# A change to a kernel

A Trainium2 kernel in Tile for eight cores. Each change is traced through the code before it is run; then its result is given, and at the end why.

## The inputs

From the reference program:

~~~python
kernel_name = 'mk_seq_postln_d1_jaxref_r4_3ed2c7'
~~~

The reference program's inputs, by name, type and shape, before any split over the cores:

~~~text
L0_attn_x: bfloat16 [8, 1024, 512]
L0_attn_Wq: bfloat16 [512, 512]
L0_attn_bq: bfloat16 [512]
L0_attn_Wk: bfloat16 [512, 512]
L0_attn_bk: bfloat16 [512]
L0_attn_Wv: bfloat16 [512, 512]
L0_attn_bv: bfloat16 [512]
L0_attn_Wo: bfloat16 [512, 512]
L0_attn_bo: bfloat16 [512]
L0_ffn_gate_w: bfloat16 [1408, 512]
L0_ffn_up_w: bfloat16 [1408, 512]
L0_ffn_down_w: bfloat16 [512, 1408]
L0_ffn_gate_s: bfloat16 [1408]
L0_ffn_up_s: bfloat16 [1408]
L0_ffn_down_s: bfloat16 [512]
~~~

## The kernel

This version passes the check below.

~~~python
import ml_dtypes
import numpy as np
from concourse import bass, mybir
BF = mybir.dt.bfloat16
F32 = mybir.dt.float32
ACT = mybir.ActivationFunctionType
OP = mybir.AluOpType
AX = mybir.AxisListType
P = 128
NEG = -1.0e30
def input_shard_spec():
    cores = ("core_a", "core_b", "hbm")
    return {
        "L0_attn_x": (cores, None, None),
        "L0_attn_Wv": (cores, None),
        "L0_attn_Wo": (cores, None),
        "L0_ffn_gate_w": (cores, None),
        "L0_ffn_up_w": (cores, None),
        "L0_ffn_down_w": (cores, None),
        "L0_ffn_gate_s": (cores,),
        "L0_ffn_up_s": (cores,),
        "L0_ffn_down_s": (cores,),
    }
def _consts():
    ident = np.eye(P, dtype=np.float32)
    mask_l = np.zeros((P, P), np.float32)
    mask_r = np.zeros((P, 512), np.float32)
    tok = (np.arange(P) // 16) % 2
    key = (np.arange(512) // 16) % 2
    for r in range(2):
        mask_l[r] = tok == r
        mask_r[r] = np.where(key != r, NEG, 0.0)
    bf = ml_dtypes.bfloat16
    return np.concatenate([ident, -ident], axis=1).astype(bf), np.concatenate([mask_l, mask_r], axis=1).astype(bf)
def kernel(tc, ins, outs):
    nc = tc.nc
    from contextlib import ExitStack
    x = ins["L0_attn_x"][0]
    out = outs[0]
    groups = [list(range(8))]
    NT = 8
    with ExitStack() as ctx:
        keep = ctx.enter_context(tc.sbuf_pool(name="keep", bufs=1))
        psa = ctx.enter_context(tc.psum_pool(name="psa", bufs=2))
        pss = ctx.enter_context(tc.psum_pool(name="pss", bufs=2))
        psf = ctx.enter_context(tc.psum_pool(name="psf", bufs=4))
        mid = ctx.enter_context(tc.sbuf_pool(name="mid", bufs=4))
        early_ctx = ExitStack()
        early = early_ctx.enter_context(tc.sbuf_pool(name="early", bufs=1))
        ident_np, mask_np = _consts()
        ident_t = keep.tile([P, 2 * P], BF, name="ident_t")
        nc.sync.dma_start(ident_t[:], nc.inline_tensor(ident_np, name="ident_c")[:])
        ident = ident_t[:, 0:128]
        neg_ident = ident_t[:, 128:256]
        xn = early.tile([P, 8, 512], BF, name="xn")
        xv = x.rearrange("(j p) e -> p j e", p=P)
        wn = {k: early.tile([P, 4, 512], BF, name="n_" + k) for k in "qk"}
        def load_wn(k):
            nc.sync.dma_start(out=wn[k][:], in_=ins["L0_attn_W" + k].rearrange("(j p) e -> p j e", p=P))
        for q in range(4):
            if q == 2:
                load_wn("q")
            nc.sync.dma_start(out=xn[:, 2 * q : 2 * q + 2, :], in_=xv[:, 2 * q : 2 * q + 2, :])
        sm = early.tile([48, 4, 32], BF, name="sm")
        for k, nm in enumerate(("L0_attn_bq", "L0_attn_bk", "L0_attn_bv")):
            nc.sync.dma_start(
                out=sm[16 * k : 16 * k + 16],
                in_=ins[nm][:].rearrange("(h d) -> h d", d=32).unsqueeze(1).to_broadcast([16, 4, 32]),
            )
        load_wn("k")
        von = early.tile([P, 512], BF, name="von")
        nc.sync.dma_start(out=von[0:64], in_=ins["L0_attn_Wv"][:, :])
        nc.sync.dma_start(out=von[64:128], in_=ins["L0_attn_Wo"][:, :])
        gun = early.tile([P, 3, 512], BF, name="gun")
        gus = early.tile([P, 3], BF, name="gus")
        nc.vector.memset(gun[32:64, 2, :], 0.0)
        nc.vector.memset(gus[32:64, 2:3], 0.0)
        for q, nm in enumerate(("gate", "up")):
            w, sv = ins[f"L0_ffn_{nm}_w"], ins[f"L0_ffn_{nm}_s"][:].unsqueeze(1)
            nc.sync.dma_start(out=gun[:, q, :], in_=w[0:128, :])
            nc.sync.dma_start(out=gun[64 * q : 64 * q + 48, 2, :], in_=w[128:176, :])
            nc.sync.dma_start(out=gus[:, q : q + 1], in_=sv[0:128])
            nc.sync.dma_start(out=gus[64 * q : 64 * q + 48, 2:3], in_=sv[128:176])
        dn = early.tile([64, 1408], BF, name="dn")
        nc.sync.dma_start(out=dn[:], in_=ins["L0_ffn_down_w"][:, :])
        ds = early.tile([P, 64], BF, name="ds")
        nc.sync.dma_start(out=ds[:], in_=ins["L0_ffn_down_s"][:].unsqueeze(0).to_broadcast([P, 64]))
        mask = keep.tile([P, 640], BF, name="mask")
        nc.sync.dma_start(mask[:], nc.inline_tensor(mask_np, name="mask_c")[:])
        mask_l = mask[:, 0:128]
        mask_r = mask[:, 128:640]
        bo = early.tile([P, 512], BF, name="bo")
        nc.sync.dma_start(out=bo[:], in_=ins["L0_attn_bo"][:].unsqueeze(0).to_broadcast([P, 512]))
        xr = keep.tile([P, NT, 512], BF, name="xr")
        xrows = x.rearrange("(h i r) e -> i h r e", h=16, i=8, r=8)
        for i in range(NT):
            nc.sync.dma_start(out=xr[:, i, :], in_=xrows[i])
        halfc = keep.tile([P, 1], F32, name="halfc")
        nc.vector.memset(halfc[:], -0.5)
        qbd_f = keep.tile([P, 128, 64], F32, name="qbd_f")
        vbd_f = keep.tile([P, 128, 64], F32, name="vbd_f")
        for t in (qbd_f, vbd_f):
            for half in range(2):
                nc.gpsimd.memset(t[:, 64 * half : 64 * half + 64, :], 0.0)
        qbd = qbd_f[:].bitcast(BF)
        vbd = vbd_f[:].bitcast(BF)
        flip = [0]
        def evac(dst, src):
            flip[0] += 1
            if flip[0] % 2:
                nc.vector.tensor_copy(dst, src)
            else:
                nc.scalar.copy(dst, src)
        def gather(dst, src, pattern):
            with tc.collective(replica_groups=groups, shared_outs=[dst], sems=1) as cc:
                (recv,) = cc.sems
                inc = cc.remote_dma_broadcast_einops(dst, src, remote_sem=recv, repeat=pattern)
                cc.wait_inc(recv, inc, acquire=[dst])
        xT = early.tile([P, 4, 1024], BF, name="xT")
        for q in range(4):
            pt = psf.tile([P, 4, 256], BF, name="pt", tag="f")
            for c in range(4):
                for j in range(2):
                    nc.tensor.transpose(pt[:, c, j * 128 : j * 128 + 128], xn[:, 2 * q + j, c * 128 : c * 128 + 128], ident)
            evac(xT[:, :, 256 * q : 256 * q + 256], pt[:])
        wT = {}
        for k in "qk":
            wT[k] = early.tile([P, 4, 512], BF, name="wT" + k)
            for c2 in range(2):
                pt = psf.tile([P, 2, 512], BF, name="pt", tag="f")
                for cc_ in range(2):
                    for j in range(4):
                        c = 2 * c2 + cc_
                        nc.tensor.transpose(pt[:, cc_, j * 128 : j * 128 + 128], wn[k][:, j, c * 128 : c * 128 + 128], ident)
                evac(wT[k][:, 2 * c2 : 2 * c2 + 2, :], pt[:])
        pst = psa.tile([P, 48], BF, name="pst", tag="a")
        nc.tensor.transpose(pst[:], sm[:].rearrange("p b d -> p (b d)"), ident[0:48, 0:48])
        small = keep.tile([P, 48], F32, name="small")
        nc.vector.tensor_copy(small[:], pst[:])
        vo_src = early.tile([P, 4, 128], BF, name="vo_src")
        pt = psa.tile([P, 4, 128], BF, name="pt2", tag="a")
        for c in range(4):
            nc.tensor.transpose(pt[:, c, :], von[:, c * 128 : c * 128 + 128], ident)
        nc.vector.tensor_copy(vo_src[:], pt[:])
        vo = keep.tile([P, 8, 4, 128], BF, name="vo")
        gather(vo[:], vo_src[:], "R p e c -> S p R e c")
        q_sb = early.tile([P, 256, 16], BF, name="q_sb")
        k_sb = keep.tile([P, 256, 16], BF, name="k_sb")
        v_sb = keep.tile([P, 256, 16], BF, name="v_sb")
        proj = dict(q=q_sb, k=k_sb, v=v_sb)
        def project(k, hps):
            n = "qkv".index(k)
            for hp in hps:
                ps = psf.tile([P, 2, 256], F32, name="psqkv", tag="f")
                for hh in range(2):
                    h = 2 * hp + hh
                    for c in range(4):
                        if k == "v":
                            w = vo[:, hp, c, 32 * hh : 32 * hh + 32]
                        else:
                            w = wT[k][:, c, 32 * h : 32 * h + 32]
                        for b in range(4):
                            nc.tensor.matmul(
                                ps[32 * b : 32 * b + 32, hh, :],
                                w,
                                xT[:, c, b::4],
                                start=(c == 0),
                                stop=(c == 3),
                                tile_position=(0, 32 * b),
                            )
                dst = proj[k][:, :, 2 * hp : 2 * hp + 2].rearrange("p m h -> p h m")
                if hp % 2 == 0:
                    nc.vector.tensor_tensor(
                        dst,
                        ps[:],
                        small[:, 16 * n + 2 * hp : 16 * n + 2 * hp + 2].unsqueeze(2).to_broadcast([P, 2, 256]),
                        op=OP.add,
                    )
                else:
                    for hh in range(2):
                        h = 2 * hp + hh
                        nc.scalar.activation(
                            dst[:, hh, :], ps[:, hh, :], ACT.Identity, bias=small[:, 16 * n + h : 16 * n + h + 1]
                        )
        def spread_q(eng, half):
            for b in range(4):
                pr = slice(32 * b, 32 * b + 32)
                eng.tensor_copy(
                    qbd[pr, 64 * half : 64 * half + 64, 32 * b : 32 * b + 32],
                    q_sb[pr, 128 * half : 128 * half + 128, :].rearrange("p (g m) h -> p g (m h)", m=2),
                )
        project("q", range(8))
        spread_q(nc.vector, 0)
        spread_q(nc.gpsimd, 1)
        gun2 = early.tile([P, 3, 512], BF, name="gun2")
        gusf = early.tile([P, 3], F32, name="gusf")
        nc.vector.tensor_copy(gusf[:, 0:2], gus[:, 0:2])
        nc.vector.tensor_copy(gusf[0:112, 2:3], gus[0:112, 2:3])
        for q in range(3):
            pr = P if q < 2 else 112
            nc.vector.tensor_scalar(gun2[0:pr, q, :], gun[0:pr, q, :], gusf[0:pr, q : q + 1], None, op0=OP.mult)
        gu_src = early.tile([P, 4, 2, 176], BF, name="gu_src")
        for q in range(3):
            pr = P if q < 2 else 112
            pt = psa.tile([P, 4, 128], BF, name="pt2", tag="a")
            for c in range(4):
                nc.tensor.transpose(pt[:, c, 0:pr], gun2[0:pr, q, c * 128 : c * 128 + 128], ident[0:pr, 0:pr])
            if q < 2:
                evac(gu_src[:, :, q, 0:128], pt[:])
            else:
                for g in range(2):
                    evac(gu_src[:, :, g, 128:176], pt[:, :, 64 * g : 64 * g + 48])
        gu = keep.tile([P, 4, 2, 1408], BF, name="gu")
        gather(
            gu[:].rearrange("p e g i -> p (e g) i"),
            gu_src[:].rearrange("p e g i -> p (e g) i"),
            "R p e i -> S p e (R i)",
        )
        d_src = early.tile([P, 11, 64], BF, name="d_src")
        pt = psa.tile([P, 11, 64], BF, name="pt2", tag="a")
        for c in range(11):
            nc.tensor.transpose(pt[:, c, :], dn[:, c * 128 : c * 128 + 128], ident[0:64, 0:64])
        nc.vector.tensor_tensor(d_src[:], pt[:], ds[:].unsqueeze(1).to_broadcast([P, 11, 64]), op=OP.mult)
        dT = keep.tile([P, 8, 11, 64], BF, name="dT")
        gather(
            dT[:].rearrange("p r c h -> p r (c h)"),
            d_src[:].rearrange("p c h -> p (c h)"),
            "R p f -> S p R f",
        )
        project("k", range(8))
        for i in range(NT):
            nc.gpsimd.tensor_tensor(xr[:, i, :], xr[:, i, :], bo[:], op=OP.add)
        scale = 1.0 / np.sqrt(32.0)
        sp, mxs, probs = {}, {}, {}
        def scores(i):
            m0 = 32 * i
            s = pss.tile([P, 16, 32], F32, name="s", tag="s")
            for g in range(16):
                nc.tensor.matmul(
                    s[:, g, :],
                    qbd[:, 16 * i + g, :],
                    k_sb[:, m0 + 2 * g : m0 + 2 * g + 2, :].rearrange("p m h -> p (m h)"),
                    start=(g == 0),
                    stop=False,
                )
            nc.tensor.matmul(s[:].rearrange("p g k -> p (g k)"), mask_l, mask_r, start=False, stop=True)
            mx = mid.tile([P, 16], BF, name="mx")
            nc.vector.tensor_reduce(mx[:], s[:], axis=AX.X, op=OP.max)
            sp[i], mxs[i] = s, mx
        def softmax(i):
            s = sp[i]
            nc.tensor.matmul(
                s[:],
                neg_ident,
                mxs[i][:].unsqueeze(2).to_broadcast([P, 16, 32]),
                start=False,
                stop=True,
                skip_group_check=True,
            )
            pe = mid.tile([P, 16, 32], BF, name="pe", bufs=2)
            nc.scalar.activation(pe[:], s[:], ACT.Exp, scale=float(scale))
            sums = mid.tile([P, 16], F32, name="sums")
            nc.vector.tensor_reduce(sums[:], pe[:], axis=AX.X, op=OP.add)
            rs = mid.tile([P, 16], F32, name="rs")
            nc.vector.reciprocal(rs[:], sums[:])
            pn = mid.tile([P, 16, 32], BF, name="pn", bufs=2)
            nc.gpsimd.tensor_tensor(pn[:], pe[:], rs[:].unsqueeze(2).to_broadcast([P, 16, 32]), op=OP.mult)
            pT = mid.tile([P, 16, 32], BF, name="pT")
            probs[i] = (pn, pT)
        def probs_t(i):
            pn, pT = probs[i]
            nc.vector.transpose(pT[:].rearrange("p g k -> p (g k)"), pn[:].rearrange("p g k -> p (g k)"))
        vts = [keep.tile([P, 32, 32], BF, name=f"vt{j}") for j in range(2)]
        def spread_v(quarter, engs):
            vt = vts[quarter % 2]
            m0 = 64 * quarter
            nc.vector.transpose(
                vt[:].rearrange("p g d -> p (g d)"), v_sb[:, m0 : m0 + 64, :].rearrange("p m h -> p (m h)")
            )
            for b in range(4):
                pr = slice(32 * b, 32 * b + 32)
                engs[b].tensor_copy(vbd[pr, 32 * quarter : 32 * quarter + 32, 32 * b : 32 * b + 32], vt[pr])
        scores(0)
        scores(1)
        project("v", range(0, 2))
        softmax(0)
        project("v", range(2, 4))
        softmax(1)
        probs_t(0)
        project("v", range(4, 8))
        probs_t(1)
        spread_v(0, [nc.vector] * 4)
        scores(2)
        scores(3)
        early_ctx.close()
        late = ctx.enter_context(tc.sbuf_pool(name="late", bufs=2, reuse_waits="tile"))
        ypool = ctx.enter_context(tc.sbuf_pool(name="ypool", bufs=1, reuse_waits="tile"))
        def layernorm(dst, z, tagp):
            st = late.tile([P, 6], F32, name=tagp + "st")
            nc.vector.bn_stats(st[:], z)
            mv = late.tile([P, 2], F32, name=tagp + "mv")
            nc.vector.bn_aggr(mv[:], st[:])
            ve = late.tile([P, 3], F32, name=tagp + "ve")
            nc.vector.tensor_scalar(ve[:, 0:1], mv[:, 1:2], 1e-5, None, op0=OP.add)
            nc.gpsimd.tensor_tensor(ve[:, 1:2], ve[:, 0:1], halfc[:], op=OP.pow)
            nc.vector.tensor_scalar(ve[:, 2:3], mv[:, 0:1], ve[:, 1:2], -1.0, op0=OP.mult, op1=OP.mult)
            nc.scalar.activation(dst, z, ACT.Identity, bias=ve[:, 2:3], scale=ve[:, 1:2])
        y = ypool.tile([P, NT, 512], BF, name="y")
        yT, oTs, hds = {}, {}, {}
        def values(i):
            pT = probs[i][1]
            o = pss.tile([P, 16, 32], F32, name="o", tag="s")
            for g in range(16):
                nc.tensor.matmul(o[:, g, :], vbd[:, 16 * i + g, :], pT[:, g, :], start=True, stop=True)
            oT = late.tile([P, 4, 16, 8], BF, name="oT")
            nc.scalar.copy(
                oT[:].rearrange("p a h r -> p r a h"),
                o[:].rearrange("p g k -> p (g k)").rearrange("p (r a h) -> p r a h", r=8, a=4),
            )
            oTs[i] = oT
        def wo(i):
            oT = oTs[i]
            zp = psa.tile([P, 8, 64], F32, name="zp", tag="a")
            for a in range(4):
                nc.tensor.matmul(
                    zp[:], oT[:, a].rearrange("p h r -> p (h r)"), vo[:, :, a, 64:128], start=(a == 0), stop=(a == 3)
                )
            z = late.tile([P, 512], F32, name="z")
            nc.vector.tensor_tensor(z[:], zp[:].rearrange("p r c -> p (r c)"), xr[:, i, :], op=OP.add)
            layernorm(y[:, i, :], z[:], "a")
        def y_t(i):
            pt = psa.tile([P, 4, 128], BF, name="ypt", tag="a")
            for c in range(4):
                nc.tensor.transpose(pt[:, c, :], y[:, i, c * 128 : c * 128 + 128], ident)
            yT[i] = late.tile([P, 4, 128], BF, name="yT")
            evac(yT[i][:], pt[:])
        def gate_up(i, grp):
            if grp == 0:
                hds[i] = late.tile([P, 11, 128], BF, name="hd")
            hd = hds[i]
            i0 = 4 * grp
            n = min(4, 11 - i0)
            acc = []
            for g in range(2):
                ps = psf.tile([P, 4, 128], F32, name="gup", tag="f")
                for k in range(n):
                    ic = i0 + k
                    for e in range(4):
                        nc.tensor.matmul(
                            ps[:, k, :],
                            gu[:, e, g, ic * 128 : ic * 128 + 128],
                            yT[i][:, e, :],
                            start=(e == 0),
                            stop=(e == 3),
                        )
                acc.append(ps)
            sg = late.tile([P, 4, 128], BF, name="sg")
            nc.scalar.activation(sg[:, 0:n], acc[0][:, 0:n], ACT.Silu)
            nc.vector.tensor_tensor(hd[:, i0 : i0 + n, :], acc[1][:, 0:n], sg[:, 0:n], op=OP.mult)
        def down(i):
            hd = hds[i]
            dp = psf.tile([P, 8, 64], F32, name="dp", tag="f")
            for ic in range(11):
                nc.tensor.matmul(dp[:], hd[:, ic, :], dT[:, :, ic, :], start=(ic == 0), stop=(ic == 10))
            z2 = late.tile([P, 512], F32, name="z2")
            nc.vector.tensor_tensor(z2[:], dp[:].rearrange("p r c -> p (r c)"), y[:, i, :], op=OP.add)
            fin = late.tile([P, 512], BF, name="fin")
            layernorm(fin[:], z2[:], "b")
            if i < NT - NS:
                dst = rows[i].rearrange("R (p e) -> R p e", p=P)
                inc = cc.remote_dma_broadcast_einops(dst, fin[:], remote_sem=cc.sems[i], repeat="R p f -> S R p f")
                cc.wait_inc(cc.sems[i], inc, acquire=[dst])
                nc.sync.dma_start(
                    out=out.rearrange("R (h i r) e -> i h R (r e)", h=16, i=8, r=8)[i],
                    in_=rows[i].rearrange("R (h k) -> h R k", h=16),
                )
            else:
                dst = rows[i][:]
                inc = cc.remote_dma_broadcast_einops(dst, fin[:], remote_sem=cc.sems[i], repeat="R p f -> S p R f")
                cc.wait_inc(cc.sems[i], inc, acquire=[dst])
                orow = out.rearrange("R (h i r) e -> i R h r e", h=16, i=8, r=8)[i]
                for R in range(8):
                    eng = nc.scalar if i == NT - 1 and R % 2 else nc.sync
                    eng.dma_start(out=orow[R], in_=dst[:, R, :])
        NS = 3
        dram = ctx.enter_context(tc.tile_pool(name="dram", bufs=1, space=bass.MemoryType.DRAM))
        rows = [dram.tile([8, 65536], BF, name=f"rows{i}") for i in range(NT - NS)]
        rows += [ypool.tile([P, 8, 512], BF, name=f"srow{i}") for i in range(NS)]
        with tc.collective(replica_groups=groups, shared_outs=[t[:] for t in rows], sems=NT) as cc:
            values(0)
            values(1)
            softmax(2)
            wo(0)
            softmax(3)
            wo(1)
            probs_t(2)
            probs_t(3)
            y_t(0)
            spread_v(1, [nc.vector] * 4)
            for i in range(NT):
                if i + 2 < NT:
                    values(i + 2)
                gate_up(i, 0)
                if i + 1 < NT:
                    y_t(i + 1)
                gate_up(i, 1)
                gate_up(i, 2)
                j = 4 + 2 * i
                if j < NT:
                    scores(j)
                    scores(j + 1)
                if i + 2 < NT:
                    wo(i + 2)
                if j < NT:
                    softmax(j)
                    softmax(j + 1)
                    probs_t(j)
                    probs_t(j + 1)
                down(i)
                if i < 2:
                    spread_v(2 + i, [nc.vector, nc.vector, nc.gpsimd, nc.gpsimd])
~~~

## The check

Each version is built for the chip and then run in the instruction-level simulator with its race detector on. The run must end, and the outputs must be finite and agree with the reference within bounds. A version can fail by a data race, a semaphore race, a deadlock, NaN or inf, wrong values, a read of memory that it has not written, or a refusal by the build. The simulator fills memory that was never written with NaN and refuses most reads of bytes that still belong to an earlier tile. Tile gives a tile its slot at its first write; tiles of one tag take their slots in the order in which the code first writes them, while other ready work may be reordered; a deadlock over slots is found when the kernel is built.

## Change 1, to the kernel above

~~~diff
--- before.py
+++ after.py
@@ -32,6 +32,14 @@
         mask_r[r] = np.where(key != r, NEG, 0.0)
     bf = ml_dtypes.bfloat16
     return np.concatenate([ident, -ident], axis=1).astype(bf), np.concatenate([mask_l, mask_r], axis=1).astype(bf)
+class _InOrder:
+    def __init__(self, tc, eng):
+        self._tc, self._eng = tc, eng
+    def __getattr__(self, name):
+        f = getattr(self._eng, name)
+        def issue(*args, **kwargs):
+            return self._tc.keep_in_program_order(f(*args, **kwargs))
+        return issue
 def kernel(tc, ins, outs):
     nc = tc.nc
     from contextlib import ExitStack
@@ -148,6 +156,7 @@
         k_sb = keep.tile([P, 256, 16], BF, name="k_sb")
         v_sb = keep.tile([P, 256, 16], BF, name="v_sb")
         proj = dict(q=q_sb, k=k_sb, v=v_sb)
+        pe_, dve, act, pool = (_InOrder(tc, e) for e in (nc.tensor, nc.vector, nc.scalar, nc.gpsimd))
         def project(k, hps):
             n = "qkv".index(k)
             for hp in hps:
@@ -160,7 +169,7 @@
                         else:
                             w = wT[k][:, c, 32 * h : 32 * h + 32]
                         for b in range(4):
-                            nc.tensor.matmul(
+                            pe_.matmul(
                                 ps[32 * b : 32 * b + 32, hh, :],
                                 w,
                                 xT[:, c, b::4],
@@ -170,7 +179,7 @@
                             )
                 dst = proj[k][:, :, 2 * hp : 2 * hp + 2].rearrange("p m h -> p h m")
                 if hp % 2 == 0:
-                    nc.vector.tensor_tensor(
+                    dve.tensor_tensor(
                         dst,
                         ps[:],
                         small[:, 16 * n + 2 * hp : 16 * n + 2 * hp + 2].unsqueeze(2).to_broadcast([P, 2, 256]),
@@ -179,7 +188,7 @@
                 else:
                     for hh in range(2):
                         h = 2 * hp + hh
-                        nc.scalar.activation(
+                        act.activation(
                             dst[:, hh, :], ps[:, hh, :], ACT.Identity, bias=small[:, 16 * n + h : 16 * n + h + 1]
                         )
         def spread_q(eng, half):
@@ -190,21 +199,21 @@
                     q_sb[pr, 128 * half : 128 * half + 128, :].rearrange("p (g m) h -> p g (m h)", m=2),
                 )
         project("q", range(8))
-        spread_q(nc.vector, 0)
-        spread_q(nc.gpsimd, 1)
+        spread_q(dve, 0)
+        spread_q(pool, 1)
         gun2 = early.tile([P, 3, 512], BF, name="gun2")
         gusf = early.tile([P, 3], F32, name="gusf")
-        nc.vector.tensor_copy(gusf[:, 0:2], gus[:, 0:2])
-        nc.vector.tensor_copy(gusf[0:112, 2:3], gus[0:112, 2:3])
+        dve.tensor_copy(gusf[:, 0:2], gus[:, 0:2])
+        dve.tensor_copy(gusf[0:112, 2:3], gus[0:112, 2:3])
         for q in range(3):
             pr = P if q < 2 else 112
-            nc.vector.tensor_scalar(gun2[0:pr, q, :], gun[0:pr, q, :], gusf[0:pr, q : q + 1], None, op0=OP.mult)
+            dve.tensor_scalar(gun2[0:pr, q, :], gun[0:pr, q, :], gusf[0:pr, q : q + 1], None, op0=OP.mult)
         gu_src = early.tile([P, 4, 2, 176], BF, name="gu_src")
         for q in range(3):
             pr = P if q < 2 else 112
             pt = psa.tile([P, 4, 128], BF, name="pt2", tag="a")
             for c in range(4):
-                nc.tensor.transpose(pt[:, c, 0:pr], gun2[0:pr, q, c * 128 : c * 128 + 128], ident[0:pr, 0:pr])
+                pe_.transpose(pt[:, c, 0:pr], gun2[0:pr, q, c * 128 : c * 128 + 128], ident[0:pr, 0:pr])
             if q < 2:
                 evac(gu_src[:, :, q, 0:128], pt[:])
             else:
@@ -219,8 +228,8 @@
         d_src = early.tile([P, 11, 64], BF, name="d_src")
         pt = psa.tile([P, 11, 64], BF, name="pt2", tag="a")
         for c in range(11):
-            nc.tensor.transpose(pt[:, c, :], dn[:, c * 128 : c * 128 + 128], ident[0:64, 0:64])
-        nc.vector.tensor_tensor(d_src[:], pt[:], ds[:].unsqueeze(1).to_broadcast([P, 11, 64]), op=OP.mult)
+            pe_.transpose(pt[:, c, :], dn[:, c * 128 : c * 128 + 128], ident[0:64, 0:64])
+        dve.tensor_tensor(d_src[:], pt[:], ds[:].unsqueeze(1).to_broadcast([P, 11, 64]), op=OP.mult)
         dT = keep.tile([P, 8, 11, 64], BF, name="dT")
         gather(
             dT[:].rearrange("p r c h -> p r (c h)"),
@@ -229,27 +238,30 @@
         )
         project("k", range(8))
         for i in range(NT):
-            nc.gpsimd.tensor_tensor(xr[:, i, :], xr[:, i, :], bo[:], op=OP.add)
+            pool.tensor_tensor(xr[:, i, :], xr[:, i, :], bo[:], op=OP.add)
         scale = 1.0 / np.sqrt(32.0)
-        sp, mxs, probs = {}, {}, {}
-        def scores(i):
+        NS = 3
+        dram = ctx.enter_context(tc.tile_pool(name="dram", bufs=1, space=bass.MemoryType.DRAM))
+        rows = [dram.tile([8, 65536], BF, name=f"rows{i}") for i in range(NT - NS)]
+        smx, mxs, pes, sms, rcs, pns, pTs = ({} for _ in range(7))
+        def s_mm(i):
             m0 = 32 * i
-            s = pss.tile([P, 16, 32], F32, name="s", tag="s")
+            s = smx[i] = pss.tile([P, 16, 32], F32, name="s", tag="s")
             for g in range(16):
-                nc.tensor.matmul(
+                pe_.matmul(
                     s[:, g, :],
                     qbd[:, 16 * i + g, :],
                     k_sb[:, m0 + 2 * g : m0 + 2 * g + 2, :].rearrange("p m h -> p (m h)"),
                     start=(g == 0),
                     stop=False,
                 )
-            nc.tensor.matmul(s[:].rearrange("p g k -> p (g k)"), mask_l, mask_r, start=False, stop=True)
-            mx = mid.tile([P, 16], BF, name="mx")
-            nc.vector.tensor_reduce(mx[:], s[:], axis=AX.X, op=OP.max)
-            sp[i], mxs[i] = s, mx
-        def softmax(i):
-            s = sp[i]
-            nc.tensor.matmul(
+            pe_.matmul(s[:].rearrange("p g k -> p (g k)"), mask_l, mask_r, start=False, stop=True)
+        def s_max(i):
+            mxs[i] = mid.tile([P, 16], BF, name="mx")
+            dve.tensor_reduce(mxs[i][:], smx[i][:], axis=AX.X, op=OP.max)
+        def s_exp(i):
+            s = smx[i]
+            pe_.matmul(
                 s[:],
                 neg_ident,
                 mxs[i][:].unsqueeze(2).to_broadcast([P, 16, 32]),
@@ -257,83 +269,106 @@
                 stop=True,
                 skip_group_check=True,
             )
-            pe = mid.tile([P, 16, 32], BF, name="pe", bufs=2)
-            nc.scalar.activation(pe[:], s[:], ACT.Exp, scale=float(scale))
-            sums = mid.tile([P, 16], F32, name="sums")
-            nc.vector.tensor_reduce(sums[:], pe[:], axis=AX.X, op=OP.add)
+            pes[i] = mid.tile([P, 16, 32], BF, name="pe", bufs=2)
+            act.activation(pes[i][:], s[:], ACT.Exp, scale=float(scale))
+        def s_sum(i):
+            sms[i] = mid.tile([P, 16], F32, name="sums")
+            dve.tensor_reduce(sms[i][:], pes[i][:], axis=AX.X, op=OP.add)
+        def s_norm(i):
             rs = mid.tile([P, 16], F32, name="rs")
-            nc.vector.reciprocal(rs[:], sums[:])
-            pn = mid.tile([P, 16, 32], BF, name="pn", bufs=2)
-            nc.gpsimd.tensor_tensor(pn[:], pe[:], rs[:].unsqueeze(2).to_broadcast([P, 16, 32]), op=OP.mult)
-            pT = mid.tile([P, 16, 32], BF, name="pT")
-            probs[i] = (pn, pT)
-        def probs_t(i):
-            pn, pT = probs[i]
-            nc.vector.transpose(pT[:].rearrange("p g k -> p (g k)"), pn[:].rearrange("p g k -> p (g k)"))
+            dve.reciprocal(rs[:], sms[i][:])
+            pns[i] = mid.tile([P, 16, 32], BF, name="pn", bufs=2)
+            pool.tensor_tensor(pns[i][:], pes[i][:], rs[:].unsqueeze(2).to_broadcast([P, 16, 32]), op=OP.mult)
+        def s_t(i):
+            pTs[i] = mid.tile([P, 16, 32], BF, name="pT")
+            dve.transpose(pTs[i][:].rearrange("p g k -> p (g k)"), pns[i][:].rearrange("p g k -> p (g k)"))
         vts = [keep.tile([P, 32, 32], BF, name=f"vt{j}") for j in range(2)]
-        def spread_v(quarter, engs):
-            vt = vts[quarter % 2]
+        def v_t(quarter):
             m0 = 64 * quarter
-            nc.vector.transpose(
-                vt[:].rearrange("p g d -> p (g d)"), v_sb[:, m0 : m0 + 64, :].rearrange("p m h -> p (m h)")
+            dve.transpose(
+                vts[quarter % 2][:].rearrange("p g d -> p (g d)"),
+                v_sb[:, m0 : m0 + 64, :].rearrange("p m h -> p (m h)"),
             )
-            for b in range(4):
+        def v_spread(quarter, engs):
+            for b, e in enumerate(engs):
                 pr = slice(32 * b, 32 * b + 32)
-                engs[b].tensor_copy(vbd[pr, 32 * quarter : 32 * quarter + 32, 32 * b : 32 * b + 32], vt[pr])
-        scores(0)
-        scores(1)
+                dst = vbd[pr, 32 * quarter : 32 * quarter + 32, 32 * b : 32 * b + 32]
+                if e is act:
+                    act.copy(dst, vts[quarter % 2][pr])
+                else:
+                    e.tensor_copy(dst, vts[quarter % 2][pr])
+        s_mm(0)
+        s_max(0)
+        s_mm(1)
+        s_max(1)
         project("v", range(0, 2))
-        softmax(0)
+        s_exp(0)
+        s_sum(0)
+        s_norm(0)
         project("v", range(2, 4))
-        softmax(1)
-        probs_t(0)
-        project("v", range(4, 8))
-        probs_t(1)
-        spread_v(0, [nc.vector] * 4)
-        scores(2)
-        scores(3)
+        s_exp(1)
+        s_sum(1)
+        s_norm(1)
+        project("v", range(4, 6))
+        s_t(0)
+        project("v", range(6, 8))
+        s_t(1)
+        s_mm(2)
+        s_mm(3)
+        v_t(0)
+        v_spread(0, [dve, dve, act, pool])
+        s_max(2)
+        s_max(3)
         early_ctx.close()
         late = ctx.enter_context(tc.sbuf_pool(name="late", bufs=2, reuse_waits="tile"))
         ypool = ctx.enter_context(tc.sbuf_pool(name="ypool", bufs=1, reuse_waits="tile"))
-        def layernorm(dst, z, tagp):
+        rows += [ypool.tile([P, 8, 512], BF, name=f"srow{i}") for i in range(NS)]
+        y = ypool.tile([P, NT, 512], BF, name="y")
+        yT, os_, oTs, hds, zs, zps, pts, sgs, ups = ({} for _ in range(9))
+        def ln_stats(z, tagp):
             st = late.tile([P, 6], F32, name=tagp + "st")
-            nc.vector.bn_stats(st[:], z)
+            dve.bn_stats(st[:], z)
             mv = late.tile([P, 2], F32, name=tagp + "mv")
-            nc.vector.bn_aggr(mv[:], st[:])
+            dve.bn_aggr(mv[:], st[:])
             ve = late.tile([P, 3], F32, name=tagp + "ve")
-            nc.vector.tensor_scalar(ve[:, 0:1], mv[:, 1:2], 1e-5, None, op0=OP.add)
-            nc.gpsimd.tensor_tensor(ve[:, 1:2], ve[:, 0:1], halfc[:], op=OP.pow)
-            nc.vector.tensor_scalar(ve[:, 2:3], mv[:, 0:1], ve[:, 1:2], -1.0, op0=OP.mult, op1=OP.mult)
-            nc.scalar.activation(dst, z, ACT.Identity, bias=ve[:, 2:3], scale=ve[:, 1:2])
-        y = ypool.tile([P, NT, 512], BF, name="y")
-        yT, oTs, hds = {}, {}, {}
-        def values(i):
-            pT = probs[i][1]
-            o = pss.tile([P, 16, 32], F32, name="o", tag="s")
+            dve.tensor_scalar(ve[:, 0:1], mv[:, 1:2], 1e-5, None, op0=OP.add)
+            pool.tensor_tensor(ve[:, 1:2], ve[:, 0:1], halfc[:], op=OP.pow)
+            pool.tensor_scalar(ve[:, 2:3], mv[:, 0:1], ve[:, 1:2], -1.0, op0=OP.mult, op1=OP.mult)
+            return ve
+        def ln_apply(dst, z, ve):
+            act.activation(dst, z, ACT.Identity, bias=ve[:, 2:3], scale=ve[:, 1:2])
+        def av_mm(i):
+            o = os_[i] = pss.tile([P, 16, 32], F32, name="o", tag="s")
             for g in range(16):
-                nc.tensor.matmul(o[:, g, :], vbd[:, 16 * i + g, :], pT[:, g, :], start=True, stop=True)
-            oT = late.tile([P, 4, 16, 8], BF, name="oT")
-            nc.scalar.copy(
-                oT[:].rearrange("p a h r -> p r a h"),
-                o[:].rearrange("p g k -> p (g k)").rearrange("p (r a h) -> p r a h", r=8, a=4),
+                pe_.matmul(o[:, g, :], vbd[:, 16 * i + g, :], pTs[i][:, g, :], start=True, stop=True)
+        def av_ev(i):
+            oTs[i] = late.tile([P, 4, 16, 8], BF, name="oT")
+            act.copy(
+                oTs[i][:].rearrange("p a h r -> p r a h"),
+                os_[i][:].rearrange("p g k -> p (g k)").rearrange("p (r a h) -> p r a h", r=8, a=4),
             )
-            oTs[i] = oT
-        def wo(i):
-            oT = oTs[i]
-            zp = psa.tile([P, 8, 64], F32, name="zp", tag="a")
+        def wo_mm(i):
+            zp = zps[i] = psa.tile([P, 8, 64], F32, name="zp", tag="a")
             for a in range(4):
-                nc.tensor.matmul(
-                    zp[:], oT[:, a].rearrange("p h r -> p (h r)"), vo[:, :, a, 64:128], start=(a == 0), stop=(a == 3)
+                pe_.matmul(
+                    zp[:], oTs[i][:, a].rearrange("p h r -> p (h r)"), vo[:, :, a, 64:128], start=(a == 0), stop=(a == 3)
                 )
+        def z_stats(i):
             z = late.tile([P, 512], F32, name="z")
-            nc.vector.tensor_tensor(z[:], zp[:].rearrange("p r c -> p (r c)"), xr[:, i, :], op=OP.add)
-            layernorm(y[:, i, :], z[:], "a")
-        def y_t(i):
+            dve.tensor_tensor(z[:], zps[i][:].rearrange("p r c -> p (r c)"), xr[:, i, :], op=OP.add)
+            zs[i] = (z, ln_stats(z[:], "a"))
+        def z_norm(i):
+            z, ve = zs[i]
+            ln_apply(y[:, i, :], z[:], ve)
+        def y_t(i, eng):
             pt = psa.tile([P, 4, 128], BF, name="ypt", tag="a")
             for c in range(4):
-                nc.tensor.transpose(pt[:, c, :], y[:, i, c * 128 : c * 128 + 128], ident)
+                pe_.transpose(pt[:, c, :], y[:, i, c * 128 : c * 128 + 128], ident)
             yT[i] = late.tile([P, 4, 128], BF, name="yT")
-            evac(yT[i][:], pt[:])
+            if eng is act:
+                act.copy(yT[i][:], pt[:])
+            else:
+                eng.tensor_copy(yT[i][:], pt[:])
         def gate_up(i, grp):
             if grp == 0:
                 hds[i] = late.tile([P, 11, 128], BF, name="hd")
@@ -346,7 +381,7 @@
                 for k in range(n):
                     ic = i0 + k
                     for e in range(4):
-                        nc.tensor.matmul(
+                        pe_.matmul(
                             ps[:, k, :],
                             gu[:, e, g, ic * 128 : ic * 128 + 128],
                             yT[i][:, e, :],
@@ -355,17 +390,17 @@
                         )
                 acc.append(ps)
             sg = late.tile([P, 4, 128], BF, name="sg")
-            nc.scalar.activation(sg[:, 0:n], acc[0][:, 0:n], ACT.Silu)
-            nc.vector.tensor_tensor(hd[:, i0 : i0 + n, :], acc[1][:, 0:n], sg[:, 0:n], op=OP.mult)
+            act.activation(sg[:, 0:n], acc[0][:, 0:n], ACT.Silu)
+            dve.tensor_tensor(hd[:, i0 : i0 + n, :], acc[1][:, 0:n], sg[:, 0:n], op=OP.mult)
         def down(i):
             hd = hds[i]
             dp = psf.tile([P, 8, 64], F32, name="dp", tag="f")
             for ic in range(11):
-                nc.tensor.matmul(dp[:], hd[:, ic, :], dT[:, :, ic, :], start=(ic == 0), stop=(ic == 10))
+                pe_.matmul(dp[:], hd[:, ic, :], dT[:, :, ic, :], start=(ic == 0), stop=(ic == 10))
             z2 = late.tile([P, 512], F32, name="z2")
-            nc.vector.tensor_tensor(z2[:], dp[:].rearrange("p r c -> p (r c)"), y[:, i, :], op=OP.add)
+            dve.tensor_tensor(z2[:], dp[:].rearrange("p r c -> p (r c)"), y[:, i, :], op=OP.add)
             fin = late.tile([P, 512], BF, name="fin")
-            layernorm(fin[:], z2[:], "b")
+            ln_apply(fin[:], z2[:], ln_stats(z2[:], "b"))
             if i < NT - NS:
                 dst = rows[i].rearrange("R (p e) -> R p e", p=P)
                 inc = cc.remote_dma_broadcast_einops(dst, fin[:], remote_sem=cc.sems[i], repeat="R p f -> S R p f")
@@ -382,40 +417,59 @@
                 for R in range(8):
                     eng = nc.scalar if i == NT - 1 and R % 2 else nc.sync
                     eng.dma_start(out=orow[R], in_=dst[:, R, :])
-        NS = 3
-        dram = ctx.enter_context(tc.tile_pool(name="dram", bufs=1, space=bass.MemoryType.DRAM))
-        rows = [dram.tile([8, 65536], BF, name=f"rows{i}") for i in range(NT - NS)]
-        rows += [ypool.tile([P, 8, 512], BF, name=f"srow{i}") for i in range(NS)]
         with tc.collective(replica_groups=groups, shared_outs=[t[:] for t in rows], sems=NT) as cc:
-            values(0)
-            values(1)
-            softmax(2)
-            wo(0)
-            softmax(3)
-            wo(1)
-            probs_t(2)
-            probs_t(3)
-            y_t(0)
-            spread_v(1, [nc.vector] * 4)
+            av_mm(0)
+            av_mm(1)
+            av_ev(0)
+            av_ev(1)
+            s_exp(2)
+            s_exp(3)
+            wo_mm(0)
+            s_sum(2)
+            wo_mm(1)
+            z_stats(0)
+            s_norm(2)
+            s_sum(3)
+            s_norm(3)
+            z_norm(0)
+            z_stats(1)
+            y_t(0, dve)
+            z_norm(1)
+            v_t(1)
+            s_t(2)
+            s_t(3)
+            v_spread(1, [dve, dve, act, pool])
             for i in range(NT):
+                j = 4 + 2 * i
+                gate_up(i, 0)
                 if i + 2 < NT:
-                    values(i + 2)
-                gate_up(i, 0)
+                    av_mm(i + 2)
+                    av_ev(i + 2)
+                gate_up(i, 1)
                 if i + 1 < NT:
-                    y_t(i + 1)
-                gate_up(i, 1)
+                    y_t(i + 1, dve if i % 2 else act)
                 gate_up(i, 2)
-                j = 4 + 2 * i
                 if j < NT:
-                    scores(j)
-                    scores(j + 1)
+                    s_mm(j)
+                    s_max(j)
                 if i + 2 < NT:
-                    wo(i + 2)
+                    wo_mm(i + 2)
+                    z_stats(i + 2)
                 if j < NT:
-                    softmax(j)
-                    softmax(j + 1)
-                    probs_t(j)
-                    probs_t(j + 1)
+                    s_mm(j + 1)
+                    s_max(j + 1)
+                    s_exp(j)
+                    s_exp(j + 1)
+                    s_sum(j)
+                    s_norm(j)
+                    s_sum(j + 1)
+                    s_norm(j + 1)
+                if i + 2 < NT:
+                    z_norm(i + 2)
+                if i < 2:
+                    v_t(2 + i)
+                    v_spread(2 + i, [dve, dve, pool, pool])
+                if j < NT:
+                    s_t(j)
+                    s_t(j + 1)
                 down(i)
-                if i < 2:
-                    spread_v(2 + i, [nc.vector, nc.vector, nc.gpsimd, nc.gpsimd])
~~~

### Trace

1. The diff, in order.
 - `_InOrder` wraps an engine; each call goes through `tc.keep_in_program_order`.
 - `pe_, dve, act, pool` wrap tensor, vector, scalar and gpsimd. `project`, `spread_q`, the `gun2`/`gusf` scaling, the gate/up and down transposes and the `xr` add now use them. `evac` and the first transposes do not.
 - `NS`, `dram` and the DRAM `rows` move up, before the scores; the `srow` tiles and `y` are made after `early_ctx.close()`.
 - `scores`/`softmax`/`probs_t` split into `s_mm`, `s_max`, `s_exp`, `s_sum`, `s_norm`, `s_t`: pss tag "s", mid tags mx, pe, sums, rs, pn, pT.
 - `spread_v` splits into `v_t` and `v_spread`, some copies on ScalarE and GpSimd.
 - `layernorm` splits into `ln_stats` and `ln_apply`; one `tensor_scalar` moves to GpSimd.
 - `values` and `wo` split into `av_mm`, `av_ev`, `wo_mm`, `z_stats`, `z_norm`: pss "s", psa "a", late tags. `y_t` takes its engine.
 - The early sequence, the prologue inside the collective and the loop are reordered.

2. Operands on new engines. `pool.tensor_scalar(ve[:, 2:3], mv[:, 0:1], ve[:, 1:2], ...)` reads and writes only SBUF. `act.copy(dst, vts[...][pr])` is SBUF to SBUF, BF. `act.copy(yT[i][:], pt[:])` reads PSUM, which the Trainium skill's PSUM page allows ScalarE. No `pool` call takes a PSUM operand: `pns` reads `pes` and `rs`, `ve` is SBUF, `v_spread` reads `vts`. All legal.

3. Names and writers. `smx`, `mxs`, `pes`, `sms`, `pns`, `pTs` are filled before use: `s_mm(0)` before `s_max(0)`, `s_exp(0)`, `s_sum(0)`, `s_norm(0)`, then `s_t(0)`. `os_[0]` by `av_mm(0)`, `oTs[0]` by `av_ev(0)`, `zps[0]` by `wo_mm(0)`, `zs[0]` by `z_stats(0)`, then `z_norm(0)` writes `y[:, 0, :]` before `y_t(0, dve)`. `rows` has five DRAM tiles, then three `srow`, eight in all, matching `sems=NT`. No read precedes its writer.

4. `v_spread` and `vts`: `v_t(2)` rewrites `vts[0]`, whose readers are the copies of `v_spread(0)`, issued much earlier; `v_t(3)` rewrites `vts[1]` after `v_spread(1)`. Tile tracks these write-after-read pairs across engines. Quarter 1 covers `vbd` rows 32 to 63, and its first reader `av_mm(2)` (row 32) comes in trip 0 after `v_spread(1)`. `av_mm(4)` (row 64) comes in trip 2, after `v_spread(2)` in trip 0. That holds.

5. Slots of mid. `pe` and `pn` have two each: pn 2 needs pn 0 freed by `s_t(0)`, earlier; pn 4 needs `s_t(2)`, in the prologue. `pT` has four: pT 4 needs `av_mm(0)`, pT 6 (trip 1) needs `av_mm(2)` of trip 0. None waits on something later.

6. Slots of psa, two. Prologue order is zp0, zp1, ypt0. ypt0 needs zp0 read by the add of `z_stats(0)`, which precedes `y_t(0, dve)`. In trip 0, ypt1 needs zp1's read in `z_stats(1)`, earlier; zp2 needs ypt0's copy, earlier. Closed by those positions. psf with four: each `gate_up` group takes two and frees them with its Silu and multiply, before the next pair needs them.

7. Slots of pss, two. Banks: psa 2, pss 2, psf 4 make 8, and an `s` or `o` tile is 16 × 32 × 4 = 2048 bytes, one bank. Both names carry `tag="s"`, so the first writes run s0, s1, s2, s3, o0, o1, then o2, s4, s5 and so on.
 - s0, s1 take the two slots. `s_mm(2)` needs s0 freed: its last reader is the Exp of `s_exp(0)`, whose neg_ident matmul is earlier on TensorE. Likewise s3 and `s_exp(1)`. Good.
 - s2 and s3 now hold both slots. Their accessors are `s_mm`, `s_max` and, last, `s_exp(2)` and `s_exp(3)`.
 - The next tile is o0, by `av_mm(0)`: `os_[i] = pss.tile([P, 16, 32], F32, name="o", tag="s")`.

8. Can o0 get a slot? The printed order is
 `av_mm(0)`, `av_mm(1)`, `av_ev(0)`, `av_ev(1)`, `s_exp(2)`, `s_exp(3)`.
 o0 needs s2 released, and a release waits for all accessors of s2. One is the `pe_.matmul(s[:], neg_ident, ...)` in `s_exp(2)`, and the Exp that reads it after. That matmul is behind `av_mm(0)` on the same wrapped engine, and both go through `keep_in_program_order`. So `av_mm(0)` waits for the release of s2, the release waits for the matmul of `s_exp(2)`, and that matmul may not precede `av_mm(0)`: a cycle.

9. Did the earlier version have it? It also wrote `values(0)`, `values(1)` before `softmax(2)`, with s2 and s3 live. There the softmax matmul was an ordinary `nc.tensor.matmul`, ready while `values(0)` lacked a slot, so the scheduler could place it first; `softmax(2)` first-writes no tile of tag "s", so tag order did not block it. The wrapper takes that freedom away. ScalarE has the same shape: `av_ev(0)` stands ahead of the Exp of `s_exp(2)`.

10. Could another line free a slot sooner? `s_max(2)` and `s_max(3)` only read s2 and s3. No copy of the scores out of PSUM exists, and `bufs=2` for pss is unchanged. Is the cycle repeated in the loop? Trip 0 writes o2, s4, s5, then `s_exp(4)` and `s_exp(5)` before o3 in trip 1, so the loop is clean; only the prologue closes the cycle. The body of `keep_in_program_order` is not printed; its name and the one-class wrapper state the per-engine order used here.

11. Weighing. Legality, writers, other tags and the accumulations show no fault. The pss cycle in the prologue is met on every schedule, since it rests on fixed program order and a fixed slot count, and a slot deadlock is found while building. The forecast is a deadlock at `av_mm(0)`, waiting on s2.

Verdict before the run: it deadlocks (chance of passing: 4 in 100).

### Result

The version deadlocked.

~~~text
concourse.bass_interp.DeadlockException: Deadlock detected!
Tile o_1294 (needed by I-1295, InstMatmult from kernel.py::41) is waiting for a slot of tag 's' of pool 'pss' (bufs=2); all of that tag's slots are held by s_1236, s_1254.
If the tiles on a line above must be live at the same time, raise bufs= for their tag or give some of them another tag.
Core 0, ins I-1296, InstMatmult from kernel.py::41 deadlocked waiting for instruction I-1295, InstMatmult from kernel.py::41 to start in instruction I-1296
Core 0, ins I-1297, InstMatmult from kernel.py::41 deadlocked waiting for instruction I-1295, InstMatmult from kernel.py::41 to start in instruction I-1297
Core 0, ins I-1299, InstMatmult from kernel.py::41 deadlocked waiting for instruction I-1296, InstMatmult from concourse/kernels/
~~~

## Trying a fix

Step 8 found it: o_1294 is o0, I-1295 its first matmul in `av_mm(0)`, and s_1236 and s_1254 are s2 and s3. The last message line is cut. Both exponentials must precede `av_mm(0)`; hoisting these two calls keeps the program order and the two slots.

~~~diff
--- before.py
+++ after.py
@@ -419,10 +419,10 @@
                     eng.dma_start(out=orow[R], in_=dst[:, R, :])
         with tc.collective(replica_groups=groups, shared_outs=[t[:] for t in rows], sems=NT) as cc:
+            s_exp(2)
+            s_exp(3)
             av_mm(0)
             av_mm(1)
             av_ev(0)
             av_ev(1)
-            s_exp(2)
-            s_exp(3)
             wo_mm(0)
             s_sum(2)
~~~

Now s2 and s3 are released by work ahead of o0 and o1. `pe` 2 and 3 reuse tiles whose sums and norms come earlier. In the loop, s4 and s5 follow `av_ev(1)` and `av_ev(2)`, and o3 follows `s_exp(4)`. Tags of psa, psf, mid and late likewise free each slot by earlier calls. Left are faults the deadlock hid: `pool.tensor_scalar`, or the moved `srow` and DRAM tiles. These look legal, so passing is likely. Chance of passing: 88 in 100.

The patched version passed the check.

The pass confirms that releasing s2 and s3 before `av_mm(0)` clears the slot deadlock, and that the check finds no second fault behind it; the patched version was not run on a chip. The patch cures the fault for the check. It gives up the place of `av_mm(0)` ahead of both score groups' `neg_ident` matmuls. The sentence before the run that both exponentials must precede `av_mm(0)` is too strict: o0 needs only one of the two slots. An untested, looser order is `s_exp(2)`, `av_mm(0)`, `s_exp(3)`, `av_mm(1)`.

## Why change 1 failed

When all slots of its tag are held, a tile that needs a slot can be written only if at least one holder of its tag can be released without waiting for that write. Here s2 and s3 hold both slots, and the `neg_ident` matmuls of `s_exp(2)` and `s_exp(3)`, which each release waits for, are pinned behind `av_mm(0)` on TensorE. The slot rule comes from the account under "The check" and from the message; the body of `keep_in_program_order` is not printed. Before the change, the plain `nc.tensor.matmul` of `softmax(2)` left the scheduler free to place it ahead of `values(0)`.

On a chip. The build stops while the instructions are being ordered, so no program exists and nothing reaches a chip.

The trace in hindsight. The forecast was right. Step 8 decided it, with the holders supplied by step 7; step 9 named what protected the passing kernel.

Steps 8 and 9 rest on the body of `keep_in_program_order`, which is not printed, as step 10 says; the result agrees with per-engine order. Step 10's claim that the loop is clean is supported by the patched version, which leaves the loop's order as it stands.

The pass also agrees with the checks of legality, writers and other slots in steps 2 to 6. The one hunk moves two calls within the prologue and changes no pool, tag or slot count. The `pe` slots that the moved calls need were already released by `s_norm(0)` and `s_norm(1)`.

To carry over. When a change pins an engine's instructions to program order, walk each pool tag in that order. At each first write that finds all slots held, check that at least one holder has no accessor that must wait for that write, through the pinned order of an engine or through a dependency. Count all tile names that share the tag.
